# A change to a kernel

A Trainium2 kernel in Tile for eight cores. Each change is traced through the code before it is run; then its result is given, and at the end why.

## The inputs

From the reference program:

~~~python
kernel_name = 'mk_cond_seq_d1_seqx_r2_1c16f7'
~~~

The reference program's inputs, by name, type and shape, before any split over the cores:

~~~text
x: bfloat16 [16, 512, 512]
condB_gatescore: bfloat16 [16]
L0_cond_Wq: bfloat16 [512, 512]
L0_cond_bq: bfloat16 [512]
L0_cond_Wk: bfloat16 [512, 512]
L0_cond_bk: bfloat16 [512]
L0_cond_Wv: bfloat16 [512, 512]
L0_cond_bv: bfloat16 [512]
L0_cond_Wo: bfloat16 [512, 512]
L0_cond_bo: bfloat16 [512]
L0_cond_W1: bfloat16 [512, 2048]
L0_cond_b1: bfloat16 [2048]
L0_cond_W2: bfloat16 [2048, 512]
L0_cond_b2: bfloat16 [512]
L0_cond_gamma1: bfloat16 [512]
L0_cond_beta1: bfloat16 [512]
L0_cond_gamma2: bfloat16 [512]
L0_cond_beta2: bfloat16 [512]
~~~

## The kernel

This version passes the check below.

~~~python
from concourse import mybir
import concourse.bass as bass
import concourse.tile as tile
from concourse.masks import make_identity
from concourse.libnrt import PhysicalAddress, get_dma_mask_from_physical, logical_to_physical_core_id
BF = mybir.dt.bfloat16
F32 = mybir.dt.float32
I32 = mybir.dt.int32
ALU = mybir.AluOpType
ACT = mybir.ActivationFunctionType
AX = mybir.AxisListType
P = 128
T = 512
C = 512
H = 16
DH = 32
FF = 2048
NB = 2
NT = 4
KC = 4
KF = 16
EPS = 1e-5
SCALE = 1.0 / (32.0 ** 0.5)
BOUND = 75.0
OFF = (0, 512, 896, 1152)
WID = (512, 384, 256, 128)
def input_shard_spec():
    ax = ("core_a", "core_b", "hbm")
    return {"x": (ax, None, None), "condB_gatescore": (ax,)}
def kernel(tc, ins, outs):
    nc = tc.nc
    W = {k[len("L0_cond_"):]: v for k, v in ins.items() if k.startswith("L0_cond_")}
    x_in, g_in = ins["x"], ins["condB_gatescore"]
    out = outs[0]
    with (
        tc.sbuf_pool(name="const", bufs=1) as cp,
        tc.sbuf_pool(name="wts", bufs=1) as wp,
        tc.sbuf_pool(name="act", bufs=1) as ap_,
        tc.sbuf_pool(name="work", bufs=2) as wk,
        tc.sbuf_pool(name="small", bufs=4) as sm,
        tc.psum_pool(name="ps_m", bufs=3) as ps_m,
        tc.psum_pool(name="ps_c", bufs=1) as ps_c,
    ):
        at_cm = tc.sbuf_pool(name="attn", bufs=1)
        at = at_cm.__enter__()
        ps_s_cm = tc.psum_pool(name="ps_s", bufs=2)
        ps_s = ps_s_cm.__enter__()
        order = tc.manual_schedule(engines={mybir.EngineType.PE, mybir.EngineType.Pool,
                                         mybir.EngineType.DVE, mybir.EngineType.Activation})
        order.__enter__()
        xs = [[ap_.tile([P, C], BF, name=f"x{b}{i}") for i in range(NT)] for b in range(NB)]
        for i in range(NT):
            nc.sync.dma_start(out=xs[0][i][:], in_=x_in[0, i * P:(i + 1) * P, :])
        rows = {}
        def load_vecs(names, eng):
            n = sum(c for _, c in names)
            vec = cp.tile([n, P], BF, name=f"vec{names[0][0]}")
            colv = cp.tile([P, n], F32, name=f"col{names[0][0]}")
            r0 = 0
            for nme, c in names:
                eng.dma_start(out=vec[r0:r0 + c, :], in_=W[nme].rearrange("(r p) -> r p", p=P))
                rows[nme] = (colv, r0)
                r0 += c
            def to_cols():
                pt = ps_m.tile([P, 512], BF, name="pm")
                nc.tensor.transpose(pt[:, 0:n], vec[:], ident[0:n, 0:n])
                nc.vector.tensor_copy(colv[:], pt[:, 0:n])
            return to_cols
        cols1 = load_vecs((("gamma1", 4), ("beta1", 4), ("bq", 4), ("bk", 4)), nc.scalar)
        def load_w(nme, kc, n, eng):
            t = (at if nme in ("Wq", "Wk", "Wv") else wp).tile([P, kc, n], BF, name=f"w_{nme}")
            eng.dma_start(out=t[:], in_=W[nme].rearrange("(k p) n -> p k n", p=P))
            return t
        bvb = cp.tile([P, C], BF, name="bvb")
        nc.scalar.dma_start(out=bvb[:], in_=W["bv"][:].partition_broadcast(P))
        Wv = load_w("Wv", KC, C, nc.sync)
        Wq = load_w("Wq", KC, C, nc.sync)
        Wk = load_w("Wk", KC, C, nc.sync)
        for i in range(NT):
            nc.sync.dma_start(out=xs[1][i][:], in_=x_in[1, i * P:(i + 1) * P, :])
        Wo = load_w("Wo", KC, C, nc.sync)
        W1 = load_w("W1", KC, FF, nc.sync)
        W2 = load_w("W2", KF, C, nc.sync)
        ident = cp.tile([P, P], BF, name="ident")
        make_identity(nc, ident[:])
        nhalf = cp.tile([P, 1], F32, name="nhalf")
        nc.vector.memset(nhalf[:], -0.5)
        epsc = cp.tile([P, 1], F32, name="epsc")
        nc.vector.memset(epsc[:], EPS)
        sel = cp.tile([P, 4], BF, name="sel")
        nc.vector.memset(sel[:], 0.0)
        for hh in range(4):
            nc.vector.memset(sel[32 * hh:32 * hh + 32, hh:hh + 1], 1.0)
        ones16 = cp.tile([H, P], BF, name="ones16")
        nc.vector.memset(ones16[:], 1.0)
        gate = cp.tile([P, NB], BF, name="gate")
        nc.gpsimd.dma_start(out=gate[:], in_=g_in[:].partition_broadcast(P))
        bob = cp.tile([P, C], BF, name="bob")
        nc.gpsimd.dma_start(out=bob[:], in_=W["bo"][:].partition_broadcast(P))
        b2b = cp.tile([P, C], BF, name="b2b")
        nc.gpsimd.dma_start(out=b2b[:], in_=W["b2"][:].partition_broadcast(P))
        cols2 = load_vecs((("gamma2", 4), ("beta2", 4), ("b1", 16)), nc.gpsimd)
        def col(nme, k):
            t, r0 = rows[nme]
            return t[:, r0 + k:r0 + k + 1]
        gf = cp.tile([P, NB], F32, name="gf")
        nc.gpsimd.tensor_copy(gf[:], gate[:])
        QT = [at.tile([P, KC, T], BF, name=f"QT{b}") for b in range(NB)]
        KT = [at.tile([P, KC, T], BF, name=f"KT{b}") for b in range(NB)]
        V = [at.tile([P, NT, H, DH + 1], BF, name=f"V{b}") for b in range(NB)]
        ctx = [at.tile([P, NT, H, DH], BF, name=f"ctx{b}") for b in range(NB)]
        for b in range(NB):
            nc.gpsimd.memset(V[b][:, :, :, DH:DH + 1], 1.0)
        def ln_stats(src, on_act=False):
            st = sm.tile([P, 6], F32, name="bn_st")
            nc.vector.bn_stats(st[:], src)
            mv = sm.tile([P, 2], F32, name="bn_mv")
            nc.vector.bn_aggr(mv[:], st[:])
            ve = sm.tile([P, 1], F32, name="bn_ve")
            rs = sm.tile([P, 1], F32, name="bn_rs")
            if on_act:
                nc.scalar.activation(ve[:], mv[:, 1:2], ACT.Sqrt, bias=epsc[:])
            else:
                nc.gpsimd.tensor_scalar(ve[:], mv[:, 1:2], EPS, None, ALU.add)
                nc.gpsimd.tensor_tensor(rs[:], ve[:], nhalf[:], ALU.pow)
            def norm(dst):
                if on_act:
                    nc.vector.reciprocal(rs[:], ve[:])
                nc.vector.tensor_scalar(dst, src, mv[:, 0:1], rs[:], ALU.subtract, ALU.mult)
            return norm
        def transpose_chunks(srcs, gname, bname, dst):
            def mk(k):
                def f():
                    p = ps_m.tile([P, 512], BF, name="pm")
                    for i in range(NT):
                        nc.tensor.transpose(p[:, i * P:(i + 1) * P], srcs[i][:, k * P:(k + 1) * P], ident[:])
                    nc.vector.tensor_scalar(dst[:, k, :], p[:], col(gname, k), col(bname, k), ALU.mult, ALU.add)
                return f
            return [mk(k) for k in range(KC)]
        safe_scale = [None] * NB
        bad_i = [None] * NB
        def qkv_chunks(b):
            st = {}
            st["norms"] = []
            st["xn"] = []
            def ln_st(i):
                st["norms"].append(ln_stats(xs[b][i][:], on_act=(b == 0)))
            def ln_nm(i):
                t = wk.tile([P, C], BF, name="xn", bufs=5)
                st["norms"][i](t[:])
                st["xn"].append(t)
                if b == 1 and i == NT - 1:
                    st["hT"] = wk.tile([P, KC, T], BF, name="hT", bufs=2)
                    st["tr"] = transpose_chunks(st["xn"], "gamma1", "beta1", st["hT"])
            def tr_tile(i):
                if i == 0:
                    st["hT"] = wk.tile([P, KC, T], BF, name="hT", bufs=2)
                dst = st["hT"]
                p = ps_s.tile([P, 2, 1024], BF, name="s")
                for k in range(KC):
                    nc.tensor.transpose(p[:, k % 2, (k // 2) * P:(k // 2 + 1) * P], st["xn"][i][:, k * P:(k + 1) * P],
                                        ident[:])
                for k in range(KC):
                    src = p[:, k % 2, (k // 2) * P:(k // 2 + 1) * P]
                    d = dst[:, k, i * P:(i + 1) * P]
                    if k % 2:
                        nc.scalar.activation(d, src, ACT.Identity, bias=col("beta1", k), scale=col("gamma1", k))
                    else:
                        nc.vector.tensor_scalar(d, src, col("gamma1", k), col("beta1", k), ALU.mult, ALU.add)
            pend = []
            def sel_mm():
                which, g, sq = pend.pop(0)
                nrm = st["nrm"]
                for i in range(NT):
                    nc.tensor.matmul(nrm[:, i, which, 4 * g:4 * g + 4], lhsT=sq[:, i * P:(i + 1) * P], rhs=sel[:],
                                     start=True, stop=True)
            def qk(which, g):
                if which == 0 and g == 0:
                    st["nrm"] = ps_m.tile([P, NT, 2, H], F32, name="pm")
                Wm, bn, dst = ((Wq, "bq", QT[b]), (Wk, "bk", KT[b]))[which]
                hT = st["hT"]
                p = ps_m.tile([P, 512], F32, name="pm")
                for k in range(KC):
                    nc.tensor.matmul(p[:], lhsT=Wm[:, k, g * P:(g + 1) * P], rhs=hT[:, k, :],
                                     start=(k == 0), stop=(k == KC - 1))
                if b == 0 and which == 1:
                    nc.scalar.activation(dst[:, g, :], p[:], ACT.Identity, bias=col(bn, g))
                else:
                    nc.vector.tensor_scalar(dst[:, g, :], p[:], col(bn, g), None, ALU.add)
                sq = at.tile([P, T], BF, name="sq", bufs=3)
                if b == 0:
                    nc.scalar.activation(sq[:], p[:], ACT.Square, bias=col(bn, g))
                else:
                    nc.gpsimd.tensor_tensor(sq[:], dst[:, g, :], dst[:, g, :], ALU.mult)
                if len(pend) == 2:
                    sel_mm()
                pend.append((which, g, sq))
            def check1():
                while pend:
                    sel_mm()
                nmx = sm.tile([P, 2, H], BF, name="nmx")
                nc.vector.tensor_reduce(nmx[:], st["nrm"][:].rearrange("p i w h -> p w h i"), AX.X, ALU.max)
                st["nmx"] = nmx
            def check2():
                pt = ps_m.tile([P, 2, P], BF, name="pm")
                for w in range(2):
                    nc.tensor.transpose(pt[0:H, w, :], st["nmx"][:, w, :], ident[:])
                nmax = sm.tile([H, 2], F32, name="nmax")
                nc.vector.tensor_reduce(nmax[:], pt[0:H], AX.X, ALU.max)
                prod = sm.tile([H, 1], F32, name="nprod")
                nc.vector.tensor_tensor(prod[:], nmax[:, 0:1], nmax[:, 1:2], ALU.mult)
                bad = sm.tile([H, 1], BF, name="nbad")
                nc.vector.tensor_scalar(bad[:], prod[:], (BOUND / SCALE) ** 2, None, ALU.is_gt)
                st["bad"] = bad
            def check3():
                pc = ps_m.tile([P, 512], F32, name="pm")
                nc.tensor.matmul(pc[:, 0:1], lhsT=ones16[:], rhs=st["bad"][:], start=True, stop=True)
                ss = cp.tile([P, 1], F32, name=f"safe{b}")
                nc.vector.tensor_scalar(ss[:], pc[:, 0:1], 0.5, SCALE, ALU.is_lt, ALU.mult)
                safe_scale[b] = ss
                bi = cp.tile([1, 1], I32, name=f"bad{b}")
                nc.vector.tensor_scalar(bi[:], pc[0:1, 0:1], 0.5, None, ALU.is_gt)
                bad_i[b] = bi
            def v(i):
                hT = st["hT"]
                p = ps_m.tile([P, 512], F32, name="pm")
                for k in range(KC):
                    nc.tensor.matmul(p[:], lhsT=hT[:, k, i * P:(i + 1) * P], rhs=Wv[:, k, :],
                                     start=(k == 0), stop=(k == KC - 1))
                nc.vector.tensor_tensor(V[b][:, i, :, 0:DH], p[:].rearrange("p (h d) -> p h d", h=H),
                                        bvb[:].rearrange("p (h d) -> p h d", h=H), ALU.add)
            def each(fn, n=NT):
                return [(lambda i=i: fn(i)) for i in range(n)]
            return dict(st=each(ln_st), nm=each(ln_nm), trt=each(tr_tile), tr=each(lambda k: st["tr"][k]()), v=each(v),
                        qk=[(lambda w=w, g=g: qk(w, g)) for w in range(2) for g in range(4)],
                        ck=[check1, check2, check3])
        last_exp = [None]
        last_mask = {}
        def after(inst, prev, why):
            tc.add_manual_dep(inst.ins, prev.ins.name,
                              mybir.DependencyInfo(mybir.DependencyClass.NoSync, mybir.DependencyReason.SCHED_ONLY),
                              reason=why)
        def attn_visits(b):
            pts = {}
            def score(p_, unit):
                g, pr = divmod(p_, 2)
                if unit[0] == 0:
                    pts[p_] = at.tile([P, 2, 1280], BF, name="pT", bufs=3)
                pt_ = pts[p_]
                s = ps_s.tile([P, 2, 512], F32, name="s")
                o0 = OFF[unit[0]]
                w = sum(WID[j] for j in unit)
                for j in unit:
                    for hh in range(2):
                        q = 32 * (2 * pr + hh)
                        o = OFF[j] - o0
                        nc.tensor.matmul(s[:, hh, o:o + WID[j]],
                                         lhsT=KT[b][q:q + 32, g, j * P:(j + 1) * P],
                                         rhs=QT[b][q:q + 32, g, j * P:T],
                                         start=True, stop=True)
                e = nc.scalar.activation(pt_[:, :, o0:o0 + w], s[:, :, 0:w], ACT.Exp, scale=safe_scale[b][:])
                last_exp[0] = e
                for j in unit:
                    blk = pt_[:, :, OFF[j]:OFF[j] + P]
                    last_mask[b, g] = nc.gpsimd.affine_select(out=blk, in_=blk, compare_op=ALU.is_ge, fill=0.0, base=0,
                                                              pattern=[[0, 2], [1, P]], channel_multiplier=-1)
            def av(p_):
                g, pr = divmod(p_, 2)
                pt_ = pts.pop(p_)
                c = ps_c.tile([P, NT, 2, DH + 1], F32, name="c")
                h0 = 4 * g + 2 * pr
                for i in range(NT):
                    for hh in range(2):
                        for j in range(i + 1):
                            o = OFF[j] + (i - j) * P
                            nc.tensor.matmul(c[:, i, hh, :], lhsT=pt_[:, hh, o:o + P], rhs=V[b][:, j, h0 + hh, :],
                                             start=(j == 0), stop=(j == i))
                r = sm.tile([P, NT, 2, 1], F32, name="rl")
                nc.vector.reciprocal(r[:], c[:, :, :, DH:DH + 1])
                nc.vector.tensor_tensor(ctx[b][:, :, h0:h0 + 2, :], c[:, :, :, 0:DH],
                                        r[:].broadcast_to([P, NT, 2, DH]), ALU.mult)
            vis = []
            for p_ in range(8):
                def va(p_=p_):
                    score(p_, (0,))
                    score(p_, (1,))
                def vb(p_=p_):
                    score(p_, (2, 3))
                    if p_ > 0:
                        av(p_ - 1)
                vis += [va, vb]
            return vis, lambda: av(7)
        def exact_block(b, qk, g, hh, i):
            q, kw = 32 * hh, (i + 1) * P
            s = ps_m.tile([P, 512], F32, name="pm")
            nc.tensor.matmul(s[:, 0:kw], lhsT=qk[q:q + 32, 0, i * P:(i + 1) * P], rhs=qk[q:q + 32, 1, 0:kw],
                             start=True, stop=True)
            sb = at.tile([P, 512], F32, name="ex_s", bufs=1)
            nc.vector.tensor_scalar(sb[:, 0:kw], s[:, 0:kw], SCALE, None, ALU.mult)
            nc.gpsimd.affine_select(out=sb[:, i * P:kw], in_=sb[:, i * P:kw], compare_op=ALU.is_ge,
                                    fill=-1.0e38, base=0, pattern=[[-1, P]], channel_multiplier=1)
            m = sm.tile([P, 1], F32, name="ex_m")
            nc.vector.tensor_reduce(m[:], sb[:, 0:kw], AX.X, ALU.max)
            nc.vector.tensor_scalar(sb[:, 0:kw], sb[:, 0:kw], m[:], -1.0e4, ALU.subtract, ALU.max)
            pe = at.tile([P, 512], BF, name="ex_p", bufs=1)
            nc.scalar.activation(pe[:, 0:kw], sb[:, 0:kw], ACT.Exp)
            pt = ps_m.tile([P, 512], BF, name="pm")
            for j in range(i + 1):
                nc.tensor.transpose(pt[:, j * P:(j + 1) * P], pe[:, j * P:(j + 1) * P], ident[:])
            pts = at.tile([P, 512], BF, name="ex_t", bufs=1)
            nc.vector.tensor_copy(pts[:, 0:kw], pt[:, 0:kw])
            c = ps_m.tile([P, 512], F32, name="pm")
            for j in range(i + 1):
                nc.tensor.matmul(c[:, 0:DH + 1], lhsT=pts[:, j * P:(j + 1) * P],
                                 rhs=V[b][:, j, bass.ds(4 * g + hh, 1), :].rearrange("p a d -> p (a d)"),
                                 start=(j == 0), stop=(j == i))
            r = sm.tile([P, 1], F32, name="ex_r")
            nc.vector.reciprocal(r[:], c[:, DH:DH + 1])
            nc.vector.tensor_scalar(ctx[b][:, i, bass.ds(4 * g + hh, 1), :].rearrange("p a d -> p (a d)"),
                                    c[:, 0:DH], r[:], None, ALU.mult)
        def exact_attn(b):
            rv = nc.values_load(bad_i[b][:], min_val=0, max_val=1)
            with tc.If(rv > 0):
                with tc.For_i(0, 4, 1) as g:
                    qk = at.tile([P, 2, T], BF, name="ex_qk", bufs=1)
                    nc.vector.tensor_copy(qk[:, 0:1, :], QT[b][:, bass.ds(g, 1), :])
                    nc.vector.tensor_copy(qk[:, 1:2, :], KT[b][:, bass.ds(g, 1), :])
                    for hh in range(4):
                        for i in range(NT):
                            exact_block(b, qk, g, hh, i)
        rr = {}
        h2T = {}
        def oproj_chunks(b):
            st = {"xn": []}
            def init():
                st["cT"] = wk.tile([P, KC, T], BF, name="cT", bufs=1)
            def p_gb():
                st["xb"] = []
                gb = wk.tile([P, C], F32, name="gb", bufs=1)
                nc.gpsimd.tensor_tensor(gb[:], bob[:], b2b[:], ALU.add)
                nc.gpsimd.tensor_scalar(gb[:], gb[:], gf[:, b:b + 1], None, ALU.mult)
                st["gb"] = gb
            def p_xb(i):
                xb = wk.tile([P, C], F32, name="xb", bufs=4)
                nc.gpsimd.tensor_tensor(xb[:], xs[b][i][:], bob[:], ALU.add)
                st["xb"].append(xb)
            def p_rr(i):
                r_ = wk.tile([P, C], F32, name="rr", bufs=8)
                nc.gpsimd.tensor_tensor(r_[:], xs[b][i][:], st["gb"][:], ALU.add)
                rr[b, i] = r_
            prep = [p_gb] + [(lambda i=i: p_xb(i)) for i in range(NT)] + [(lambda i=i: p_rr(i)) for i in range(NT)]
            def tr(i):
                p = ps_m.tile([P, 512], BF, name="pm")
                src = ctx[b][:, i].rearrange("p h d -> p (h d)")
                for k in range(KC):
                    nc.tensor.transpose(p[:, k * P:(k + 1) * P], src[:, k * P:(k + 1) * P], ident[:])
                nc.vector.tensor_copy(st["cT"][:, :, i * P:(i + 1) * P], p[:].rearrange("p (k t) -> p k t", k=KC))
            def mm(i):
                xb = st["xb"][i]
                p = ps_m.tile([P, 512], F32, name="pm")
                for k in range(KC):
                    nc.tensor.matmul(p[:], lhsT=st["cT"][:, k, i * P:(i + 1) * P], rhs=Wo[:, k, :],
                                     start=(k == 0), stop=(k == KC - 1))
                t = wk.tile([P, C], F32, name="x1", bufs=3)
                nc.vector.tensor_tensor(t[:], p[:], xb[:], ALU.add)
                ga = wk.tile([P, C], F32, name="ga", bufs=4)
                nc.scalar.activation(ga[:], p[:], ACT.Identity, scale=gf[:, b:b + 1])
                st.setdefault("ga", []).append(ga)
                st.setdefault("norms", []).append(ln_stats(t[:]))
                if i > 0:
                    norm(i - 1)
            def norm(i):
                n = wk.tile([P, C], BF, name="xn", bufs=5)
                st["norms"][i](n[:])
                st["xn"].append(n)
            def ln2_end():
                norm(NT - 1)
                for i in range(NT):
                    nc.gpsimd.tensor_tensor(rr[b, i][:], rr[b, i][:], st["ga"][i][:], ALU.add)
                if True:
                    h2T[b] = wk.tile([P, KC, T], BF, name="hT", bufs=2)
                    st["tr"] = transpose_chunks(st["xn"], "gamma2", "beta2", h2T[b])
            trs = [(lambda i=i: tr(i)) for i in range(NT)]
            mms = [(lambda i=i: mm(i)) for i in range(NT)]
            t2 = [(lambda k=k: st["tr"][k]()) for k in range(KC)]
            return init, prep, trs, mms + [ln2_end], t2
        gT = {0: [], 1: []}
        ps_f = [None]
        def ff1_chunk(b, f, bulk):
            if f % 4 == 0:
                gT[b].append(wk.tile([P, 4, T], BF, name="gT", bufs=6))
            gt = gT[b][f // 4]
            if bulk:
                p = ps_m.tile([P, 512], F32, name="pm")[:]
            else:
                p = ps_f[0].tile([P, 512], F32, name="f")[:]
            for k in range(KC):
                nc.tensor.matmul(p, lhsT=W1[:, k, f * P:(f + 1) * P], rhs=h2T[b][:, k, :],
                                 start=(k == 0), stop=(k == KC - 1))
            if bulk:
                nc.vector.tensor_scalar(gt[:, f % 4, :], p, col("b1", f), None, ALU.add)
                if f % 4 == 3:
                    return gt
            else:
                e = nc.scalar.activation(gt[:, f % 4, :], p, ACT.Gelu, bias=col("b1", f))
                after(e, last_exp[0], "act table order")
        osb = {}
        def ff2_chunk(b, i):
            o = ap_.tile([P, C], BF, name=f"o{b}{i}")
            p = ps_m.tile([P, 512], F32, name="pm")
            for f in range(KF):
                nc.tensor.matmul(p[:], lhsT=gT[b][f // 4][:, f % 4, i * P:(i + 1) * P], rhs=W2[:, f, :],
                                 start=(f == 0), stop=(f == KF - 1))
            nc.vector.scalar_tensor_tensor(o[:], p[:], gf[:, b:b + 1], rr[b, i][:], ALU.mult, ALU.add)
            osb[b, i, 0, C] = o
        def ff2_half(b, i, h):
            n = C // 2
            o = ap_.tile([P, n], BF, name=f"o{b}{i}{h}")
            p = ps_m.tile([P, 512], F32, name="pm")
            cs = slice(h * n, (h + 1) * n)
            for f in range(KF):
                nc.tensor.matmul(p[:, 0:n], lhsT=gT[b][f // 4][:, f % 4, i * P:(i + 1) * P], rhs=W2[:, f, cs],
                                 start=(f == 0), stop=(f == KF - 1))
            nc.vector.scalar_tensor_tensor(o[:], p[:, 0:n], gf[:, b:b + 1], rr[b, i][:, cs], ALU.mult, ALU.add)
            osb[b, i, h * n, n] = o
        q0, q1 = qkv_chunks(0), qkv_chunks(1)
        init0, prep0, tr0, mm0, t20 = oproj_chunks(0)
        init1, prep1, tr1, mm1, t21 = oproj_chunks(1)
        s0, s0_end = attn_visits(0)
        s1, s1_end = attn_visits(1)
        zt = at.tile([P, T], BF, name="sq", bufs=3)
        nc.vector.memset(zt[:], 0.0)
        warm = ps_m.tile([P, 512], F32, name="pm")
        for _ in range(9):
            nc.tensor.matmul(warm[:], lhsT=zt[:, 0:P], rhs=zt[:], start=True, stop=True)
        cols1()
        q0["st"][0]()
        q0["st"][1]()
        q0["nm"][0]()
        q0["trt"][0]()
        q0["st"][2]()
        q0["nm"][1]()
        q0["trt"][1]()
        q0["v"][0]()
        q0["st"][3]()
        q0["nm"][2]()
        q0["trt"][2]()
        q0["v"][1]()
        q0["nm"][3]()
        q0["trt"][3]()
        q0["v"][2]()
        q0["v"][3]()
        dm = sm.tile([P, 1], F32, name="dm")
        nc.scalar.activation(dm[:], epsc[:], ACT.Exp)
        ln1 = q1["st"] + q1["nm"]
        for i, f in enumerate(q0["qk"]):
            f()
            if i == 3:
                cols2()
            ln1.pop(0)()
            if i > 4:
                prep0.pop(0)()
        q0["ck"][0]()
        q1["tr"][0]()
        q1["tr"][1]()
        q0["ck"][1]()
        q1["tr"][2]()
        q1["tr"][3]()
        q0["ck"][2]()
        dense = q1["v"] + q1["qk"]
        for i, f in enumerate(s0):
            if i not in (3, 7) and dense:
                dense.pop(0)()
            f()
            if i == 14:
                q1["ck"][0]()
            if i == 15:
                q1["ck"][1]()
            if prep0 and i > 1:
                prep0.pop(0)()
        s0_end()
        q1["ck"][2]()
        s1[0]()
        s1[1]()
        exact_attn(0)
        init0()
        tr0[0]()
        tr0[1]()
        s1[2]()
        tr0[2]()
        tr0[3]()
        s1[3]()
        n = 4
        for i in range(NT):
            mm0[i]()
            s1[n]()
            n += 1
        mm0[4]()
        s1[n]()
        n += 1
        t20[0]()
        t20[1]()
        s1[n]()
        n += 1
        t20[2]()
        t20[3]()
        bulk = []
        f = 0
        while n < 16:
            s1[n]()
            n += 1
            g_ = ff1_chunk(0, f, True)
            if g_ is not None:
                bulk.append(g_)
            f += 1
            if prep1:
                prep1.pop(0)()
        while prep1:
            prep1.pop(0)()
        NBULK = 12
        g_ = ff1_chunk(0, f, True)
        f += 1
        s1_end()
        ps_s_cm.__exit__(None, None, None)
        ps_f_cm = tc.psum_pool(name="ps_f", bufs=4, reuse_waits="tile")
        ps_f[0] = ps_f_cm.__enter__()
        while f < NBULK:
            g_ = ff1_chunk(0, f, True)
            if g_ is not None:
                bulk.append(g_)
            f += 1
        for gt in bulk:
            e = nc.scalar.activation(gt[:], gt[:], ACT.Gelu)
            after(e, last_exp[0], "act table order")
        exact_attn(1)
        init1()
        for c_ in tr1:
            c_()
        for c_ in mm1:
            c_()
        while f < KF:
            ff1_chunk(0, f, False)
            f += 1
        ff2_chunk(0, 0)
        for c_ in t21:
            c_()
        for i in range(1, 4):
            ff2_chunk(0, i)
        for f in range(KF):
            ff1_chunk(1, f, False)
        for i in range(NT - 1):
            ff2_chunk(1, i)
        ff2_half(1, NT - 1, 0)
        ff2_half(1, NT - 1, 1)
        order.__exit__(None, None, None)
        ps_f_cm.__exit__(None, None, None)
        at_cm.__exit__(None, None, None)
        ev_cm = tc.sbuf_pool(name="every", bufs=1, reuse_waits="tile")
        evp = ev_cm.__enter__()
        every = {}
        keys = list(osb)
        for k in keys:
            every[k] = evp.tile([P, 8, k[3]], BF, name="ev%d%d%d" % k[:3])
        outv = out.rearrange("(r b) (i p) c -> b i p r c", b=NB, p=P)
        with tc.collective(replica_groups=[list(range(8))], shared_outs=[every[k][:] for k in keys],
                           sems=len(keys)) as cc:
            for arm in tc.SwitchCoreId([mybir.EngineType.Pool, mybir.EngineType.SP], n=128):
                rank = arm.logical % 8
                base = arm.logical - rank
                tgt = logical_to_physical_core_id(base, arm.node_id_4, trn_type="TRN2")
                if rank == 0:
                    total = sum(
                        bin(get_dma_mask_from_physical(
                            logical_to_physical_core_id(base + r, arm.node_id_4, trn_type="TRN2"), tgt)).count("1")
                        for r in range(1, 8))
                    cc.wait_entry_barrier(synchronizes=[])
                    for n, k in enumerate(keys):
                        nc.sync.dma_start(out=outv[k[0], k[1], :, 0, k[2]:k[2] + k[3]], in_=osb[k][:])
                        cc.wait_inc(cc.sems[n], total, acquire=[every[k][:]])
                        nc.sync.dma_start(out=outv[k[0], k[1], :, 1:8, k[2]:k[2] + k[3]], in_=every[k][:, 1:8, :])
                else:
                    pa = PhysicalAddress.from_phys(tgt)
                    mask = get_dma_mask_from_physical(arm.pa.phys, tgt)
                    for n, k in enumerate(keys):
                        cc.remote_dma(every[k][:, rank, :], osb[k][:], remote_sem=cc.sems[n], pid=pa.pnc,
                                      routing_id=pa.rid, dma_engine_mask=mask)
        ev_cm.__exit__(None, None, None)
~~~

## The check

Each version is built for the chip and then run in the instruction-level simulator with its race detector on. The run must end, and the outputs must be finite and agree with the reference within bounds. A version can fail by a data race, a semaphore race, a deadlock, NaN or inf, wrong values, a read of memory that it has not written, or a refusal by the build. The simulator fills memory that was never written with NaN and refuses most reads of bytes that still belong to an earlier tile. Tile gives a tile its slot at its first write; tiles of one tag take their slots in the order in which the code first writes them, while other ready work may be reordered; a deadlock over slots is found when the kernel is built.

## Change 1, to the kernel above

~~~diff
--- before.py
+++ after.py
@@ -78,6 +78,13 @@
         Wk = load_w("Wk", KC, C, nc.sync)
         for i in range(NT):
             nc.sync.dma_start(out=xs[1][i][:], in_=x_in[1, i * P:(i + 1) * P, :])
+        gate = cp.tile([P, NB], BF, name="gate")
+        nc.sync.dma_start(out=gate[:], in_=g_in[:].partition_broadcast(P))
+        bob = cp.tile([P, C], BF, name="bob")
+        nc.sync.dma_start(out=bob[:], in_=W["bo"][:].partition_broadcast(P))
+        b2b = cp.tile([P, C], BF, name="b2b")
+        nc.sync.dma_start(out=b2b[:], in_=W["b2"][:].partition_broadcast(P))
+        cols2 = load_vecs((("gamma2", 4), ("beta2", 4), ("b1", 16)), nc.sync)
         Wo = load_w("Wo", KC, C, nc.sync)
         W1 = load_w("W1", KC, FF, nc.sync)
         W2 = load_w("W2", KF, C, nc.sync)
@@ -93,18 +100,11 @@
             nc.vector.memset(sel[32 * hh:32 * hh + 32, hh:hh + 1], 1.0)
         ones16 = cp.tile([H, P], BF, name="ones16")
         nc.vector.memset(ones16[:], 1.0)
-        gate = cp.tile([P, NB], BF, name="gate")
-        nc.gpsimd.dma_start(out=gate[:], in_=g_in[:].partition_broadcast(P))
-        bob = cp.tile([P, C], BF, name="bob")
-        nc.gpsimd.dma_start(out=bob[:], in_=W["bo"][:].partition_broadcast(P))
-        b2b = cp.tile([P, C], BF, name="b2b")
-        nc.gpsimd.dma_start(out=b2b[:], in_=W["b2"][:].partition_broadcast(P))
-        cols2 = load_vecs((("gamma2", 4), ("beta2", 4), ("b1", 16)), nc.gpsimd)
         def col(nme, k):
             t, r0 = rows[nme]
             return t[:, r0 + k:r0 + k + 1]
         gf = cp.tile([P, NB], F32, name="gf")
-        nc.gpsimd.tensor_copy(gf[:], gate[:])
+        omg = cp.tile([P, NB], F32, name="omg")
         QT = [at.tile([P, KC, T], BF, name=f"QT{b}") for b in range(NB)]
         KT = [at.tile([P, KC, T], BF, name=f"KT{b}") for b in range(NB)]
         V = [at.tile([P, NT, H, DH + 1], BF, name=f"V{b}") for b in range(NB)]
@@ -156,17 +156,21 @@
                 if i == 0:
                     st["hT"] = wk.tile([P, KC, T], BF, name="hT", bufs=2)
                 dst = st["hT"]
-                p = ps_s.tile([P, 2, 1024], BF, name="s")
-                for k in range(KC):
-                    nc.tensor.transpose(p[:, k % 2, (k // 2) * P:(k // 2 + 1) * P], st["xn"][i][:, k * P:(k + 1) * P],
-                                        ident[:])
-                for k in range(KC):
-                    src = p[:, k % 2, (k // 2) * P:(k // 2 + 1) * P]
-                    d = dst[:, k, i * P:(i + 1) * P]
-                    if k % 2:
-                        nc.scalar.activation(d, src, ACT.Identity, bias=col("beta1", k), scale=col("gamma1", k))
-                    else:
-                        nc.vector.tensor_scalar(d, src, col("gamma1", k), col("beta1", k), ALU.mult, ALU.add)
+                for half in range(2):
+                    p = (ps_s if half else ps_m).tile([P, 2, 512] if half else [P, 512], F32 if half else BF,
+                                                      name="s" if half else "pm")
+                    pv = p[:, 0, 0:P].bitcast(BF) if half else p[:, 0:2 * P]
+                    for k in range(2):
+                        kk = 2 * half + k
+                        nc.tensor.transpose(pv[:, k * P:(k + 1) * P], st["xn"][i][:, kk * P:(kk + 1) * P], ident[:])
+                    for k in range(2):
+                        kk = 2 * half + k
+                        src = pv[:, k * P:(k + 1) * P]
+                        d = dst[:, kk, i * P:(i + 1) * P]
+                        if half:
+                            nc.scalar.activation(d, src, ACT.Identity, bias=col("beta1", kk), scale=col("gamma1", kk))
+                        else:
+                            nc.vector.tensor_scalar(d, src, col("gamma1", kk), col("beta1", kk), ALU.mult, ALU.add)
             pend = []
             def sel_mm():
                 which, g, sq = pend.pop(0)
@@ -191,7 +195,7 @@
                 if b == 0:
                     nc.scalar.activation(sq[:], p[:], ACT.Square, bias=col(bn, g))
                 else:
-                    nc.gpsimd.tensor_tensor(sq[:], dst[:, g, :], dst[:, g, :], ALU.mult)
+                    nc.vector.tensor_tensor(sq[:], dst[:, g, :], dst[:, g, :], ALU.mult)
                 if len(pend) == 2:
                     sel_mm()
                 pend.append((which, g, sq))
@@ -337,8 +341,10 @@
             def p_gb():
                 st["xb"] = []
                 gb = wk.tile([P, C], F32, name="gb", bufs=1)
-                nc.gpsimd.tensor_tensor(gb[:], bob[:], b2b[:], ALU.add)
-                nc.gpsimd.tensor_scalar(gb[:], gb[:], gf[:, b:b + 1], None, ALU.mult)
+                if b == 0:
+                    nc.gpsimd.tensor_copy(gf[:], gate[:])
+                    nc.gpsimd.tensor_scalar(omg[:], gf[:], -1.0, 1.0, ALU.mult, ALU.add)
+                nc.gpsimd.tensor_scalar(gb[:], b2b[:], gf[:, b:b + 1], None, ALU.mult)
                 st["gb"] = gb
             def p_xb(i):
                 xb = wk.tile([P, C], F32, name="xb", bufs=4)
@@ -346,7 +352,8 @@
                 st["xb"].append(xb)
             def p_rr(i):
                 r_ = wk.tile([P, C], F32, name="rr", bufs=8)
-                nc.gpsimd.tensor_tensor(r_[:], xs[b][i][:], st["gb"][:], ALU.add)
+                nc.scalar.activation(r_[:], xs[b][i][:], ACT.Identity, scale=omg[:, b:b + 1])
+                nc.gpsimd.tensor_tensor(r_[:], r_[:], st["gb"][:], ALU.add)
                 rr[b, i] = r_
             prep = [p_gb] + [(lambda i=i: p_xb(i)) for i in range(NT)] + [(lambda i=i: p_rr(i)) for i in range(NT)]
             def tr(i):
@@ -361,11 +368,9 @@
                 for k in range(KC):
                     nc.tensor.matmul(p[:], lhsT=st["cT"][:, k, i * P:(i + 1) * P], rhs=Wo[:, k, :],
                                      start=(k == 0), stop=(k == KC - 1))
-                t = wk.tile([P, C], F32, name="x1", bufs=3)
+                t = wk.tile([P, C], F32, name="x1", bufs=8)
                 nc.vector.tensor_tensor(t[:], p[:], xb[:], ALU.add)
-                ga = wk.tile([P, C], F32, name="ga", bufs=4)
-                nc.scalar.activation(ga[:], p[:], ACT.Identity, scale=gf[:, b:b + 1])
-                st.setdefault("ga", []).append(ga)
+                st.setdefault("x1", []).append(t)
                 st.setdefault("norms", []).append(ln_stats(t[:]))
                 if i > 0:
                     norm(i - 1)
@@ -375,15 +380,16 @@
                 st["xn"].append(n)
             def ln2_end():
                 norm(NT - 1)
+                h2T[b] = wk.tile([P, KC, T], BF, name="hT", bufs=2)
+                st["tr"] = transpose_chunks(st["xn"], "gamma2", "beta2", h2T[b])
+            def resid():
                 for i in range(NT):
-                    nc.gpsimd.tensor_tensor(rr[b, i][:], rr[b, i][:], st["ga"][i][:], ALU.add)
-                if True:
-                    h2T[b] = wk.tile([P, KC, T], BF, name="hT", bufs=2)
-                    st["tr"] = transpose_chunks(st["xn"], "gamma2", "beta2", h2T[b])
+                    nc.vector.scalar_tensor_tensor(rr[b, i][:], st["x1"][i][:], gf[:, b:b + 1], rr[b, i][:],
+                                                   ALU.mult, ALU.add)
             trs = [(lambda i=i: tr(i)) for i in range(NT)]
             mms = [(lambda i=i: mm(i)) for i in range(NT)]
             t2 = [(lambda k=k: st["tr"][k]()) for k in range(KC)]
-            return init, prep, trs, mms + [ln2_end], t2
+            return init, prep, trs, mms + [ln2_end], t2, resid
         gT = {0: [], 1: []}
         ps_f = [None]
         def ff1_chunk(b, f, bulk):
@@ -424,8 +430,8 @@
             nc.vector.scalar_tensor_tensor(o[:], p[:, 0:n], gf[:, b:b + 1], rr[b, i][:, cs], ALU.mult, ALU.add)
             osb[b, i, h * n, n] = o
         q0, q1 = qkv_chunks(0), qkv_chunks(1)
-        init0, prep0, tr0, mm0, t20 = oproj_chunks(0)
-        init1, prep1, tr1, mm1, t21 = oproj_chunks(1)
+        init0, prep0, tr0, mm0, t20, resid0 = oproj_chunks(0)
+        init1, prep1, tr1, mm1, t21, resid1 = oproj_chunks(1)
         s0, s0_end = attn_visits(0)
         s1, s1_end = attn_visits(1)
         zt = at.tile([P, T], BF, name="sq", bufs=3)
@@ -433,9 +439,9 @@
         warm = ps_m.tile([P, 512], F32, name="pm")
         for _ in range(9):
             nc.tensor.matmul(warm[:], lhsT=zt[:, 0:P], rhs=zt[:], start=True, stop=True)
-        cols1()
         q0["st"][0]()
         q0["st"][1]()
+        cols1()
         q0["nm"][0]()
         q0["trt"][0]()
         q0["st"][2]()
@@ -541,11 +547,13 @@
         while f < KF:
             ff1_chunk(0, f, False)
             f += 1
+        resid0()
         ff2_chunk(0, 0)
         for c_ in t21:
             c_()
         for i in range(1, 4):
             ff2_chunk(0, i)
+        resid1()
         for f in range(KF):
             ff1_chunk(1, f, False)
         for i in range(NT - 1):
~~~

### Trace

1. The hunks, in order.
   - The loads of `gate`, `bob`, `b2b` and the `cols2` vectors move from `nc.gpsimd` to `nc.sync`, ahead of `Wo`.
   - The early write of `gf` goes, and `omg` [128,2] F32 joins the pool `const`.
   - `tr_tile` splits its PSUM use over one `pm` tile and one `s` tile.
   - For b=1, the square moves from Pool to DVE.
   - `p_gb` writes `gf` and `omg`, and `gb` becomes b2·g.
   - `p_rr` uses ACT, then Pool.
   - `x1` goes from 3 to 8 buffers, and `ga` (4 buffers) disappears.
   - `resid` is new, on DVE, and is called before `ff2_chunk(0, 0)` and before the b=1 FF1.
   - `cols1()` moves after two `st` calls.

2. Moved loads. `load_vecs` now runs before `ident = cp.tile(...)`. Is `ident` read too early? Only the inner `to_cols` reads it, and `cols2()` is called at i == 3 of the qk loop, long after `make_identity`. The DMAs are plain bf16 to bf16 copies. The Trainium skill assigns such copies to the SP queue and ties casts and accumulates, which these are not, to GpSimd, so the operands are legal.

3. `gf` and `omg`, first writer and first reader. `prep0.pop(0)()` runs for i > 4, so i=5 runs `p_gb` for b=0, which writes `gf` from `gate` and then `omg` as 1−g. The first read of `gf` is the `tensor_scalar` two lines later, and the first read of `omg` is in `p_rr(0)`. After i=6 and 7 run `p_xb(0)` and `p_xb(1)`, the s0 loop pops at i=2 `p_xb(2)`, at i=3 `p_xb(3)`, and at i=4 to 7 the four `p_rr`. For b=1, `p_gb` finds both columns written. Every read has a writer before it.

4. `tr_tile`. half=0 takes a `pm` tile [128,512] BF and uses columns 0..255. half=1 takes an `s` tile [128,2,512] F32, and `p[:, 0, 0:P].bitcast(BF)` turns 128 fp32 words into 256 bf16 columns, 512 bytes in the first bank. The two transposes fill columns 0..127 and 128..255. Chunks kk=0,1 go through DVE and kk=2,3 through ACT, each from its own tile. For i=0 and i=3 alike, `dst[:, kk, i*P:(i+1)*P]` is covered for kk=0..3. Output dtype equals input dtype, and the runs are even and start on a word. Could DVE and ACT meet in a bank? The tiles are separate, so no.
   PSUM banks: `ps_m` 3, `ps_c` 1 (1056 bytes), `ps_s` 2×2, total 8, as before.

5. `cols1()` later. `q0["st"]` reads `epsc` and `xs`, not `col(...)`. The first `col("gamma1", ...)` is in `trt[0]`, after `cols1()`. Its `pm` tile is written after `warm`, and its copy on DVE comes after `bn_stats` of tiles 0 and 1. Those need only x loads, so no loop of waits forms.

6. The square on DVE for b=1 reads `dst`, written just before on DVE, both bf16 in SBUF. The DRAIN alone does not make same-engine read-after-write safe, but Tile tracks this pair and emits the wait. `sel_mm` then reads `sq` two trips later, with 3 slots.

7. The arithmetic. Before: x + g(bo+b2) + g·attn + g·ff. Now `rr` = x(1−g) + g·b2, then `resid` adds g·x1 with x1 = x + bo + attn. The sum is x + g(bo + b2 + attn), plus g·ff from `ff2_chunk`. The values are the same up to rounding.

8. Slot lifetimes of `x1`. Is 8 enough? `mm0` writes four and `mm1` writes four before `resid0()` reads the first four. The count is 8 live tiles, equal to `bufs=8`, so no slot wait closes a circle. `rr` has 8 tiles in 8 slots. `xb` for b=1 is written after `mm0`, so its 4 slots come free.

9. Space. `x1` grows by 5×2048 = 10240 bytes and `ga` releases 4×2048 = 8192, a net +2048, plus 32 for `omg`. Is there room? Bytes per partition, small tiles padded to 32:
   - const: vectors 256+256, columns 64+96, `bvb`, `bob`, `b2b` 3072, `ident` 256, `ones16` 256, and ten tiles at 32 (`nhalf`, `epsc`, `sel`, `gate`, `gf`, `omg`, two `safe`, two `bad`) 320. Sum 4576.
   - wts: 4096 + 16384 + 16384 = 36864.
   - act: `xs` 8192; `o` tiles 7×1024 + 2×512 = 8192. Sum 16384.
   - work: `xn` 5120, `hT` 8192, `cT` 4096, `gb` 2048, `xb` 8192, `rr` 16384, `x1` 16384, `gT` 24576. Sum 84992.
   - small: eleven tags of 32 and `nmx` at 64, times 4. Sum 1664.
   - attn: three weights 12288, `QT`/`KT` 16384, `V` 8448, `ctx` 8192, `sq` 3072, `pT` 15360, `ex_s` 2048, `ex_p` 1024, `ex_t` 1024, `ex_qk` 2048. Sum 69888.

   Total: 4576 + 36864 + 16384 + 84992 + 1664 + 69888 = 214368.

10. The limit. The Trainium skill's SBUF page gives 224 KiB active less 16 KiB of descriptor scratch, about 208 KiB, that is 212992. The earlier version comes to 214368 − 2080 = 212288, which fits with 704 bytes left. The new one is 1376 bytes over. Does something shrink at the same time? `attn` is open until after `order.__exit__`, and all of `work`, `act` and `wts` enclose it, so the pools coexist. No other tag in the diff is removed or reduced. Moving DMAs off GpSimd removes use of the descriptor rings, but no printed line shows the reserve being given back. The exact usable figure is stated only as approximate, which leaves some doubt.

11. `resid` legality. `scalar_tensor_tensor` takes SBUF fp32 `x1`, a [128,1] fp32 scalar and `rr` in place, all starting at partition 0. The form already occurs in `ff2_chunk`. ACT's `scale=omg[:, b:b + 1]` is a per-partition pointer operand, which that engine accepts.

12. Weighing. Data flow, PSUM, slots and values all close. One place does not: the sum in step 9 passes 212992 by 1376 bytes, because five more `x1` buffers cost more than `ga` returned. That would be met at the build, before any instruction runs. The forecast is a refusal for lack of SBUF space. If the allocator's real limit is a little higher, the version should pass.

Verdict before the run: the build refuses it (chance of passing: 30 in 100).

### Result

The version was refused by the build.

~~~text
ValueError: Not enough space for pool "attn" with 68.25 kb per partition, max_allocated=0 in MemoryType.SB. There was 66.75 kb per partition left
Pool allocated at kernel.py:52
~~~

## Trying a fix

Steps 9 and 10 found it: the message's 68.25 kb for "attn" is step 9's 69888 bytes, 1.5 kb above the 66.75 kb left. Eight `x1` buffers set it off. Four suffice once `resid0()` precedes `mm1`; shrinking alone would deadlock DVE's order.

~~~diff
--- before.py
+++ after.py
@@ -369,5 +369,5 @@
                     nc.tensor.matmul(p[:], lhsT=st["cT"][:, k, i * P:(i + 1) * P], rhs=Wo[:, k, :],
                                      start=(k == 0), stop=(k == KC - 1))
-                t = wk.tile([P, C], F32, name="x1", bufs=8)
+                t = wk.tile([P, C], F32, name="x1", bufs=4)
                 nc.vector.tensor_tensor(t[:], p[:], xb[:], ALU.add)
                 st.setdefault("x1", []).append(t)
@@ -543,4 +543,5 @@
         for c_ in tr1:
             c_()
+        resid0()
         for c_ in mm1:
             c_()
@@ -548,5 +549,4 @@
             ff1_chunk(0, f, False)
             f += 1
-        resid0()
         ff2_chunk(0, 0)
         for c_ in t21:
~~~

Four fewer `x1` buffers free 8192 bytes against a shortage of 1536, so "attn" fits. The `x1` writes of `mm1` wait only for `resid0` reads that stand earlier in DVE's order, and `rr` for b=0 is complete by then. The later pool "every" needs 65536 bytes, below the room of "attn". The remaining risk is a fault hidden by the refusal, such as the bitcast PSUM view in `tr_tile`; it looks small. Chance of passing: 88 in 100.

The patched version passed the check.

The run confirms that the space refusal is gone; the patched version was not run on a chip. The patch cures the fault. It gives up running `resid0` after `mm1` on DVE. With that move, `bufs=7` frees 2048 bytes and also covers the shortage. "wait only for `resid0` reads" is false: `bn_stats` and `norm` read the same tiles, also earlier on DVE.

## Why change 1 failed

All SBUF pools that are open together must fit at once, which follows from the build's report of the room left for a pool. The passing kernel holds the same "attn" tiles. Its smaller "work" and "const" pools protected it, with a spare of 544 bytes: the change's net growth of 2080 less the shortfall.

On a chip. The build refuses this version, so no program exists and nothing reaches a chip.

The trace in hindsight. The forecast was right, and by the right cause: steps 9 and 10 decided it. Step 10's "704 bytes left" is false: the message gives 2080 − 1536 = 544. Its "1376 bytes over" is false too: 69888 − 68352 = 1536. Step 12 repeats 1376. Both rest on a limit of 212992; step 9's sums and the message imply 144480 + 68352 = 212832, and no printed line explains the 160 bytes between. The result settles the doubt about a higher limit and about moved DMAs giving space back. Step 3 is false in one detail: the first read of `gf` is not the `gb` line two lines after its write but the very next line, the `tensor_scalar` that writes `omg`; the write still comes before every read. The refused version never ran. The patched version's pass bears on its remaining hunks together and proves none of them alone.

To carry over. When a change adds SBUF bytes, by more `bufs` or by new tiles, to a kernel that almost fills SBUF, add up every pool open at the same time in bytes, credit the removed tags, and treat a margin of a few hundred bytes against the approximate 208 KiB as undecided until the build reports.
